# A change to a kernel

A Trainium2 kernel in raw Bass. Each change is traced through the code before it is run; then its result is given, and at the end why.

## The inputs

The reference program's inputs, by name, type and shape:

~~~text
x: float32 [32, 256, 256]
ctx_1024: float32 [32, 256, 256]
L0_xattn_wq: float32 [256, 256]
L0_xattn_bq: float32 [256]
L0_xattn_wk: float32 [256, 256]
L0_xattn_bk: float32 [256]
L0_xattn_wv: float32 [256, 256]
L0_xattn_bv: float32 [256]
L0_xattn_wo: float32 [256, 256]
L0_xattn_bo: float32 [256]
L0_ffn_Wg: float32 [8, 256]
L0_ffn_W1: float32 [8, 512, 256]
L0_ffn_b1: float32 [8, 512]
L0_ffn_A1: float32 [8, 16, 256]
L0_ffn_B1: float32 [8, 512, 16]
L0_ffn_W2: float32 [8, 256, 512]
L0_ffn_b2: float32 [8, 256]
L0_ffn_A2: float32 [8, 16, 512]
L0_ffn_B2: float32 [8, 256, 16]
L0_ffn_W3: float32 [8, 512, 256]
L0_ffn_b3: float32 [8, 512]
L0_ffn_A3: float32 [8, 16, 256]
L0_ffn_B3: float32 [8, 512, 16]
~~~

## The kernel

This version passes the check below. Parts that the changes do not touch are left out, as marked.

~~~python
from contextlib import ExitStack
import concourse.bass as bass
from concourse import mybir
F32 = mybir.dt.float32
BF16 = mybir.dt.bfloat16
U32 = mybir.dt.uint32
I32 = mybir.dt.int32
ALU = mybir.AluOpType
ACT = mybir.ActivationFunctionType
AX_X = mybir.AxisListType.X
P = 128
D = 256
KC = D // P
HEADS = 16
DH = D // HEADS
HID = 512
MC = HID // P
EXPERTS = 8
RANK = 16
EPS = 1e-5
SCALE = DH ** -0.5
# ... lines 22 to 24 left out
REGION = TOKENS + TOK
# ... lines 26 to 28 left out
UNITS = 6
EARLY = UNITS
MAX_TILES = P - 1
LORA_A = 2 * D + HID
LORA = LORA_A + 2 * HID + D
LORA_K = 4 * RANK + 1
NB = 16
BT = 256
RING = 4
XR = 5
BANKS = 3
SLOTS = 32
# ... lines 41 to 48 stand in the diff
STEPS = range(-2, NB + 1)
FILLS = ((3, "sums", -1, 3), (6, "heads", -1, 1), (7, "keys", 2, 0), (8, "out", -1, 1), (9, "max", 0, 1),
# ... lines 51 to 55 left out
SCATTERS = (7, 10, 16, 18, 21, 24, 26, 29)
LAST_SCATTERS = (16, 18, 20, 22, 24, 26, 28, 30)
# ... lines 58 to 67 left out
def plan():
# ... lines 69 to 75 left out
    for i, fill in enumerate(order):
# ... lines 77 to 79 left out
    return place, {fill: i + 1 for i, fill in enumerate(halved)}
def program(nc, dram):
    with ExitStack() as ctx:
        sb = lambda n, s, d: ctx.enter_context(nc.sbuf_tensor(n, s, d))
        pb = lambda n, s, d: ctx.enter_context(nc.psum_tensor(n, s, d))
        sem = lambda n: ctx.enter_context(nc.semaphore(n))
# ... lines 86 to 90 left out
        ct_lo = [sb(f"ct_lo{k}", [P, KC, TOK], BF16) for k in range(2)]
        xt = {h: sb(f"xt_{h}", [P, KC, TOK], BF16) for h in ("hi", "lo")}
# ... lines 93 to 99 stand in the diff
        negmax = [sb(f"negmax{k}", [HEADS, 2, BT], BF16) for k in range(2)]
        sums_t = [sb(f"sums_t{k}", [P, 2, BT], F32) for k in range(2)]
        inverse = sb("inverse", [P, 2, 16], F32)
        heads_n = [sb(f"heads_n{k}", [P, 2, HEADS, DH], F32) for k in range(2)]
# ... lines 104 to 109 left out
        ident, ones = sb("ident", [P, P], F32), sb("ones", [P, P], F32)
# ... lines 111 to 141 left out
        before = sb("before", [P, P], BF16)
# ... lines 143 to 149 left out
        earlier = sb("earlier", [P, EXPERTS + 1, EXPERTS], F32)
# ... lines 151 to 159 left out
        head_shift = sb("head_shift", [P, 1], F32)
        tile_row_at = sb("tile_row_at", [P, 1], I32)
# ... lines 162 to 169 stand in the diff
        x1_stored = [sem(f"x1_stored{k}") for k in range(XR)]
# ... lines 171 to 179 left out
        lora_stored = sem("lora_stored")
        gate_loaded = sem("gate_loaded")
# ... lines 182 to 187 stand in the diff
        low_ready = sem("first_low_ready")
# ... lines 189 to 201 left out
        unstacked = [[sem(f"unstacked{k}_{side}") for side in ("q", "k")] for k in range(2)]
        stacked = [sem(f"stacked{k}") for k in range(RING)]
        max_stacked = [sem(f"max_stacked{k}") for k in range(RING)]
        st_ready = sem("st_ready")
        exp_done = sem("exp_done")
        s_ready = sem("s_ready")
        max_done = sem("max_done")
        pv_done = sem("pv_done")
# ... lines 210 to 217 left out
        table_ready = sem("table_ready")
# ... lines 219 to 225 stand in the diff
        CONST = 9
# ... lines 227 to 234 stand in the diff
        head_rows = [t.rearrange("p (n d) -> p n d", d=D)[:, FA * h:FA * h + FA]
# ... lines 236 to 242 stand in the diff
            xt=[xt[h][:, :, 0:FT] for h in ("hi", "lo")],
            silu=vals_f[2].rearrange("p (m t) -> p m t", t=FT), act_f=vals_f[3].rearrange("p (m t) -> p m t", t=FT),
            act=[ct_hi[k][:].rearrange("p c t -> p (c t)").rearrange("p (m t) -> p m t", t=FT) for k in range(2)],
            head_rows=head_rows, h_bank=[s_bank[0], s_bank[1], bank[0], bank[1]],
            y_bank=[pv_bank, st_bank[1]], x_bank=st_bank[0], low_bank=bank[2], last_use=last_use, bank_free=bank_free,
            ident=ident, ones=ones, number=number, padding=padding, tile_row=tile_row, tile_start=tile_start,
# ... lines 249 to 259 left out
        def fill_at(q, u):
# ... lines 261 to 263 left out
                return None
# ... lines 265 to 272 stand in the diff
        block = ctx.enter_context(nc.Block())
        @block.sync
        def _(sp):
            load_biases, load_lora, load_unit, rest = ex["sync"](sp)
            def load_x(p):
                k, turns = p % XR, p // XR
                if p == XR - 1:
                    sp.wait_ge(lora_lo_ready, 2)
                if turns:
                    sp.wait_ge(x1_stored[k], 32 * turns)
# ... lines 283 to 288 left out
            def unstack(p, side):
                name = ("queries", "keys")[side]
                for m in range(KC):
                    sp.wait_ge(*free((name, p, m)))
# ... lines 293 to 323 stand in the diff
                             padding[:, :, 0:D]).then_inc(pad_stored, 16)
                for at in [EXPERTS * REGION] + [FT * n for n in range(HEAD)]:
                    sp.dma_start(dram["rows"][at:at + FT].rearrange("(a p) d -> p a d", p=P),
# ... lines 327 to 337 stand in the diff
                for i, p in enumerate(HOMES):
                    sp.wait_ge(x1_stored[p % XR], 32 * (p // XR + 1))
                    sp.wait_ge(ln["r"]["done"], TT * (p + 1))
                    sp.dma_start(x[p % XR][:].rearrange("p a d -> p (a d)"),
# ... lines 342 to 349 stand in the diff
                        sp.wait_ge(x1_stored[p % XR], 32 * (p // XR + 1))
                for k in range(2):
                    sp.wait_ge(scattered[k], 16 * 2 * TT * len(range(k, NB - 3, 2)))
                sp.wait_ge(pv_done, 4 * (2 * NB - 2))
# ... lines 354 to 358 left out
            def load_second():
                for i, p in enumerate(HOMES):
                    sp.wait_ge(w_lo_ready, 2 * i + 2)
                    sp.dma_start(x[p % XR][:].rearrange("p a d -> p (a d)"),
                                 dram["w_units"][1][:, 2 * i:2 * i + 2].rearrange("p u n -> p (u n)"))\
                        .then_inc(w_loaded[1], 16)
# ... lines 365 to 383 left out
            sp.dma_start(gate_w[:], dram["wg"]).then_inc(gate_loaded, 16)
# ... lines 385 to 391 stand in the diff
                    load_x(q + 3)
                    load_ctx(q + 3)
                if on(q):
# ... lines 395 to 402 stand in the diff
                    load_head()
                if q == -2:
                    for side in (1, 0):
                        unstack(0, side)
                        restack(0, (side,))
                    sp.wait_ge(stacked[0], 16 * STACK_DMAS)
                    restack(1)
                elif on(q + 2):
# ... lines 411 to 416 left out
                if q == -1:
                    sp.wait_ge(lora_lo_ready, 2)
                    for g in range(4):
                        for cols, h in ((slice(0, LORA_A), g % 2), (slice(LORA_A, LORA), g // 2)):
                            sp.dma_start(dram["lora_stack"][g, :, cols], lora_b[h][:, cols])\
                                .then_inc(lora_stored, 16)
# ... lines 423 to 431 left out
            sp.wait_ge(pv_done, 8 * NB)
            load_lora(2)
            for u in range(UNITS):
# ... lines 435 to 440 left out
            rest(all_scattered)
        @block.gpsimd
        def _(pool):
            pool.memset(ones[:], 1.0).then_inc(const, 1)
            pool.memset(ones_b[:], 1.0).then_inc(const, 1)
            pool.memset(padding[:], 0.0).then_inc(const, 1)
            pool.wait_ge(const, 3)
            pool.affine_select(out=ident[:], in_=ones[:], compare_op=ALU.is_equal, fill=0.0, base=0,
                               pattern=[[-1, P]], channel_multiplier=1).then_inc(const, 1)
            pool.memset(power[:], -0.5).then_inc(const, 1)
            for k in range(RING):
                pool.memset(vals[k][:], 1.0).then_inc(vals_ones, 1)
            pool.affine_select(out=before[:], in_=ones_b[:], compare_op=ALU.is_gt, fill=0.0, base=0,
                               pattern=[[1, P]], channel_multiplier=-1).then_inc(const, 1)
            pool.iota(number[:], pattern=[[1, EXPERTS + 1]], base=0, channel_multiplier=0,
                      allow_small_or_imprecise_dtypes=True).then_inc(const, 1)
# ... lines 457 to 462 left out
            pool.iota(steps[:], pattern=[[0, EXPERTS], [FT, PARTS - 1]], base=FT, channel_multiplier=0,
                      allow_small_or_imprecise_dtypes=True)
            pool.iota(padding[:, :, ROW - 1], pattern=[[P, FA]], base=TOKENS, channel_multiplier=1,
                      allow_small_or_imprecise_dtypes=True).then_inc(const, 1)
            pool.wait_ge(const, 8)
            pool.tensor_copy(taken[:], base[:]).then_inc(const, 1)
            pool.wait_ge(const, CONST)
            send_padding, hidden_done, send, rest = ex["gpsimd"](pool)
            def split_gate():
# ... lines 472 to 475 left out
            def split_lora():
                pool.wait_ge(lora_loaded, 32)
                for part, (at, cols) in enumerate(LORA_COLS):
                    pool.tensor_copy(lora_b[0][:, cols], lora_f[part][:, at]).then_inc(lora_hi_ready, 1)
                    pool.wait_ge(lora_hi_ready, part + 1)
                    pool.tensor_tensor(lora_b[1][:, cols], lora_f[part][:, at], lora_b[0][:, cols], ALU.subtract)\
# ... lines 482 to 494 left out
            def residual(p):
# ... lines 496 to 498 left out
                for a in range(TT):
                    pool.tensor_tensor(x[p % XR][:, a, :], x[p % XR][:, a, :], bias_o[:], ALU.add)\
                        .then_inc(res_ready, 1)
            def pause(k, i):
                at = k * (2 * TT + 1) + i
                pool.tensor_tensor(hold_pool[:, at:at + 1], ones[:, 0:1], ones[:, 0:1], ALU.subtract)
# ... lines 505 to 509 left out
            def scatter(p, i):
                k = p % 2
                pool.indirect_dma_start(
                    out=dram["rows"], out_offset=bass.IndirectOffsetOnAxis(ap=slot[k][:, i:i + 1], axis=0),
# ... lines 514 to 520 stand in the diff
                if 0 <= q + 2 < NB:
# ... lines 522 to 538 left out
            pool.wait_ge(rows_loaded, 16 * HEAD)
# ... lines 540 to 546 stand in the diff
            for i in range(4):
# ... lines 548 to 571 left out
        def _(pe):
            pe.wait_ge(const, 4)
# ... lines 574 to 587 left out
            def project(out, n, m, src):
                pe.wait_ge(proj_lo, PROJ_ORDER.index(n) + 1)
                for c in range(KC):
                    ins = halves_matmul(pe, out[:], weights(n, c, slice(m * P, m * P + P)),
# ... lines 592 to 600 left out
            def values(out, p, n):
                for a in range(2):
                    tok = slice((2 * n + a) * P, (2 * n + a + 1) * P)
                    for c in range(KC):
                        ins = halves_matmul(pe, out[:, a * D:(a + 1) * D],
                                            (ct_hi[p % 2][:, c, tok], ct_lo[p % 2][:, c, tok]),
                                            weights(2, c, slice(0, D)), c == 0, c == KC - 1)
# ... lines 608 to 614 stand in the diff
            def sums(out, p, n):
                pe.wait_ge(sums_ready, 4 * p + n + 1)
                for half in range(2):
                    for i in range(2):
                        at = (2 * half + i) * P
                        ins = pe.transpose(out[:, at:at + P], sums_t[n % 2][:, i, half * P:(half + 1) * P], ident[:])
                return ins
            def heads(out, p, n):
                for i in range(2):
                    pe.wait_ge(*free(("sums", p, 2 * n + i)))
                for c in range(KC):
                    for a in range(2):
                        ins = pe.transpose(out[:, c * BT + a * P:c * BT + (a + 1) * P],
# ... lines 628 to 630 left out
            def output(out, p, n):
                pe.wait_ge(*free(("heads", p, n)))
                for a in range(2):
                    tok = slice(a * P, (a + 1) * P)
# ... lines 635 to 654 left out
            def rank(out, p, n):
                pe.wait_ge(gate_step, p * GATE + 7)
                if p == 0:
                    pe.wait_ge(const, CONST)
# ... lines 659 to 666 left out
            def run(fill):
                b, n = place[fill]
                if n:
                    pe.wait_ge(bank_free[b], n)
# ... lines 671 to 725 stand in the diff
                for _ in range(times):
                    pe.matmul(out[:].rearrange("p n t -> p (n t)")[:, 0:P], ident[:], ones[:], start=True, stop=True)
            keep_warm(pv_bank, WARM["begin"])
            for q in STEPS[:-1]:
                for u in range(SLOTS):
                    if (q, u) == (-2, SLOTS - 1):
                        keep_warm(pv_bank, WARM["keys"])
                    if (q, u) == (-1, SLOTS - LEAD):
# ... lines 734 to 744 stand in the diff
                        run(fill_at(q, u))
                    if q == NB - 1 and u in MERGES:
                        update(MERGES[u])
# ... lines 748 to 754 stand in the diff
            pe.wait_ge(w_lo_ready, UNITS)
# ... lines 756 to 773 left out
            rest()
        @block.scalar
# ... lines 776 to 784 stand in the diff
                    act.wait_ge(*ready(("sums", (g - 2) // 4, (g - 2) % 4)))
                act.copy(sums_t[g % 2][:], pv_bank[:]).then_inc(sums_ready, 1)
            def high(fill):
# ... lines 788 to 790 left out
                if name == "turn":
                    act.copy(xt["hi"][:, n, :], out[:]).then_inc(half_ready, 1)
                elif name == "norm":
                    act.copy(rt["hi"][:, n, :], out[:]).then_inc(half_ready, 1)
                elif name == "heads":
                    act.copy(ht["hi"][:], out[:].rearrange("p (c t) -> p c t", t=BT)).then_inc(half_ready, 1)
                elif name == "max":
# ... lines 798 to 804 stand in the diff
                    if p and n == 0:
                        act.wait_ge(unstacked[(p - 1) % 2][side], 16 * ((p - 1) // 2 + 1))
                    act.activation(qk[:, side, 0, :, n, :], out[:].rearrange("p (b t) -> p b t", t=BT), ACT.Identity,
                                   bias=bias_qk[:, side, n:n + 1]).then_inc(half_ready, 1)
            def keep_values(fill):
                _, p, n = fill
                act.wait_ge(*ready(fill))
                if p < 2:
                    act.wait_ge(vals_ones, RING)
                act.copy(vals[(2 * p + n) % RING][:, :, :, 0:DH],
                         of(fill)[:].rearrange("p (a h d) -> p a h d", a=2, d=DH)).then_inc(free(fill)[0], 1)
            def split_ctx(p):
                act.wait_ge(ctx_loaded[p % 2], 16 * (p // 2 + 1))
                act.copy(ct_hi[p % 2][:], ctx_in[p % 2][:]).then_inc(ct_hi_ready, 1)
            def normalize(n, p, half):
                t, s = norms[n], ln[n]
                act.wait_ge(s["shift"], p + 1)
                if n == "r" and half == 0 and p > 1:
                    act.wait_ge(scattered[p % 2], 16 * 2 * TT * (p // 2))
                for a in (2 * half, 2 * half + 1):
                    out = xn[:, a, :] if n == "a" else row[p % 2][:, a, 0:D]
                    act.activation(out, x[p % XR][:, a, :], ACT.Identity, bias=t["shift"][:, a:a + 1],
                                   scale=t["rstd"][:, a:a + 1]).then_inc(s["done"], 1)
            def gate_exp(p):
                act.wait_ge(gate_step, p * GATE + 2)
# ... lines 830 to 837 stand in the diff
                act.copy(w0[:, 0, u * 512:u * 512 + 512], w_in[u]).then_inc(w_hi_ready, 1)
            ones_rows()
            def proj_high(n):
                act.wait_ge(proj_loaded[n], 16)
                act.copy(wq["hi"][:, n].rearrange("p c d -> p (c d)"), proj_in[n]).then_inc(proj_hi, 1)
# ... lines 843 to 845 left out
            for q in STEPS[:-1]:
                for u in range(SLOTS):
                    if (q, u) == (-2, 6):
                        act.wait_ge(bias_loaded, 48)
                    if (q, u) == (-2, 13):
                        for n in PROJ_ORDER[2:]:
                            proj_high(n)
                        act.copy(bias_v_hi[:], bias_v[:].unsqueeze(2).to_broadcast([P, KC, P])).then_inc(bias_v_ready, 1)
                    if (q, u) == (0, 0):
# ... lines 855 to 862 stand in the diff
                    if u == 0 and 0 < q + 2 < NB:
                        split_ctx(q + 2)
                    for half in range(2):
                        if u == (5 if q < 0 else (5, 8)[half]) and 0 <= q + 2 < NB:
                            normalize("a", q + 2, half)
# ... lines 868 to 874 left out
                    elif fill and fill[0] == "values":
# ... lines 876 to 878 left out
            high_rows, head_tile, rest = ex["scalar"](act)
# ... lines 880 to 895 left out
            rest()
        @block.vector
# ... lines 898 to 905 stand in the diff
                    ins = dve.bn_stats(t["stats"][:, a, :], x[p % XR][:, a, :])
                if last:
                    ins.then_inc(s["step"], 1)
            def scales(n, p):
# ... lines 910 to 918 left out
                dve.tensor_scalar(t["var_eps"][:], t["mean_var"][:, :, 1], EPS, None, ALU.add)
                dve.tensor_scalar(t["neg_mean"][:], t["mean_var"][:, :, 0], -1.0, None, ALU.mult)\
                    .then_inc(s["var"], 1)
            def low(fill):
# ... lines 923 to 937 left out
                else:
                    side = 1 if name == "keys" else 0
                    dve.scalar_tensor_tensor(out=qk[:, side, 1, :, n, :], in0=out[:].rearrange("p (b t) -> p b t", t=BT),
                                             scalar=bias_qk[:, side, n:n + 1], in1=qk[:, side, 0, :, n, :],
                                             op0=ALU.add, op1=ALU.subtract).then_inc(done, 1)
            def divide(fill):
# ... lines 944 to 947 left out
                dve.reciprocal(inverse[:, n % 2], out[:, DH::32]).then_inc(inverse_ready, 1)
                dve.wait_ge(inverse_ready, g + 1)
                h = 8 * (n % 2)
                dve.tensor_tensor(heads_n[n // 2][:, :, h:h + 8, :],
                                  out[:].rearrange("p (a h d) -> p a h d", a=2, d=32)[:, :, :, 0:DH],
                                  inverse[:, n % 2].rearrange("p (a h) -> p a h", a=2).unsqueeze(3)
                                  .to_broadcast([P, 2, 8, DH]), ALU.mult).then_inc(free(fill)[0], 1)
# ... lines 955 to 990 left out
            def weigh(p):
                k = p % 2
                done(dve.tensor_tensor(weight[:], top[:, :, 0:2],
                                       top_inv[:].unsqueeze(2).to_broadcast([P, TT, 2]), ALU.mult), p, 8)
# ... lines 995 to 998 left out
                dve.tensor_scalar(token[:], token[:], float(TOK), None, ALU.add)
            def assign(fill):
                p, out = fill[1], of(fill)
                dve.wait_ge(*ready(fill))
                done(dve.tensor_tensor(place_f[:], by_expert(out[:, 0:TT * EXPERTS]),
                                       taken[:, 0:EXPERTS].unsqueeze(1).to_broadcast([P, TT, EXPERTS]), ALU.add), p, 10)
                dve.tensor_tensor(taken[:, 0:EXPERTS], out[:, TT * EXPERTS:(TT + 1) * EXPERTS],
                                  taken[:, 0:EXPERTS], ALU.add).then_inc(free(fill)[0], 1)
                done(dve.tensor_tensor(picked[:], picks[:], place_f[:].unsqueeze(2).to_broadcast(
                    [P, TT, 2, EXPERTS]), ALU.mult), p, 11)
                done(dve.tensor_reduce(slot_f[:], picked[:], AX_X, ALU.add), p, 12)
                done(dve.tensor_copy(slot[p % 2][:], slot_f[:].rearrange("p a n -> p (a n)")), p, 13)
                dve.sem_inc(slots_ready, 1)
# ... lines 1012 to 1018 stand in the diff
                dve.wait_ge(w_hi_ready, u + 1)
                dve.tensor_tensor(w0[:, 1, at], w_in[u], w0[:, 0, at], ALU.subtract).then_inc(w_lo_ready, 1)
# ... lines 1021 to 1027 stand in the diff
                n = PROJ_ORDER[i]
                dve.wait_ge(proj_hi, i + 1)
# ... lines 1030 to 1033 left out
            dve.wait_ge(const, CONST)
            for q in STEPS[:-1]:
                for u in range(SLOTS):
                    if (q, u) == (-2, 14):
# ... lines 1038 to 1040 left out
                        dve.tensor_tensor(bias_v_lo[:], bias_v[:].unsqueeze(2).to_broadcast([P, KC, P]), bias_v_hi[:],
# ... lines 1042 to 1055 left out
                    elif fill and fill[0] == "bias":
                        dve.wait_ge(*ready(fill))
                        dve.tensor_tensor(bias_o[:], of(fill)[:, 0:D], bias_o[:], ALU.add).then_inc(free(fill)[0], 1)
# ... lines 1059 to 1122 left out
            low_rows, head_tile, rest = ex["vector"](dve)
# ... lines 1124 to 1164 left out
def experts(dram, sb, sem, at):
    w, w_in, lora, b2, head_rows = at["w"], at["w_in"], at["lora"], at["b2"], at["head_rows"]
# ... lines 1167 to 1170 left out
    ident, ones, number, padding = at["ident"], at["ones"], at["number"], at["padding"]
# ... lines 1172 to 1184 left out
    const = sem("f_const")
    w_loaded = [sem(f"w_loaded{k}") for k in range(2)]
# ... lines 1187 to 1207 left out
    y_scattered = sem("y_scattered")
# ... lines 1209 to 1215 stand in the diff
    def later_tiles(engine, early_tile, tile):
# ... lines 1217 to 1224 left out
    def merged(e):
        return e * UNITS
    def loaded(e):
        return w_loaded[e % 2], (SECOND_LOADS + LOADS * ((e - 1) // 2) if e % 2 else LOADS * (e // 2))
# ... lines 1229 to 1236 left out
    def sync_program(sp):
        def pad(e, done):
            end = sp.value_load(at["row_end"][0:1, e:e + 1], min_val=0, max_val=EXPERTS * REGION)
# ... lines 1240 to 1254 left out
        def load_lora(e):
# ... lines 1256 to 1258 left out
            if e == 2:
                sp.wait_ge(at["first_lo"], UNITS)
            for g in range(4):
                sp.dma_start(lora[k][RANK * g:RANK * g + RANK, :], dram["lora_expert"][g, e])\
                    .then_inc(w_loaded[k], 16)
        def load_unit(e, u):
            sp.dma_start(w_in[e % 2][u], dram["w_units"][e][:, u]).then_inc(w_loaded[e % 2], 16)
# ... lines 1266 to 1275 left out
        def rest(all_scattered):
# ... lines 1277 to 1288 left out
    def gpsimd_program(pool):
        pool.iota(spare[:], pattern=[[1, 1]], base=TOKENS, channel_multiplier=1).then_inc(const, 1)
        pool.wait_ge(const, 1)
        pool.sem_inc(held, FA)
        def send_padding():
            pool.indirect_dma_start(
                out=dram["y"], out_offset=bass.IndirectOffsetOnAxis(ap=spare[:], axis=0),
                in_=padding[:, 0, 0:D], in_offset=None, compute_op=ALU.add).then_inc(y_scattered, 16)
        def hidden_done(T, m):
            pool.wait_ge(h_ready, T * MC + m + 1)
        def send(T):
            pool.wait_ge(y_scattered, T * (16 * FA) + 16)
            for a in range(FA):
                pool.wait_ge(held, T * FA + a + 1)
                pool.wait_ge(y_scaled, T * FA + FA + a + 1)
                pool.tensor_tensor(hold[:, a:a + 1], ones[:, 0:1], ones[:, 0:1], ALU.subtract).then_inc(held, 1)
                pool.indirect_dma_start(
                    out=dram["y"], out_offset=bass.IndirectOffsetOnAxis(ap=token[:, a:a + 1], axis=0),
                    in_=y_out[:, a, :], in_offset=None, compute_op=ALU.add).then_inc(y_scattered, 16)
        def rest():
# ... lines 1309 to 1314 left out
    def tensor_program(pe):
# ... lines 1316 to 1383 left out
        def rest():
# ... lines 1385 to 1388 left out
    def scalar_program(act):
        def high(T):
            act.wait_ge(xt_ready, T + 1)
            act.copy(xt_hi, x_bank[:]).then_inc(xt_hi_ready, 1)
# ... lines 1393 to 1400 left out
        def act_high(T, m):
            act.wait_ge(g_ready, T * MC + MC + m + 1)
            act.copy(act_hi[:, m, :], act_f[:, m, :]).then_inc(g_hi_ready, 1)
        def weights_high(e, u):
            act.wait_ge(sum_ready, merged(e - 1) + u + 1)
            act.copy(w[e % 2][:, 0, u * 512:u * 512 + 512], w_in[e % 2][u]).then_inc(w_hi_ready, 1)
# ... lines 1407 to 1421 left out
        def outer(T):
            act.wait_ge(gate_ready, T * GATE_STEPS + GATE_STEPS)
            for a in range(FA):
# ... lines 1425 to 1427 left out
                act.activation(y_out[:, a, :], y_sum[:, a, :], ACT.Copy,
                               scale=gate[:, a:a + 1]).then_inc(y_scaled, 1)
# ... lines 1430 to 1443 left out
        def rest():
# ... lines 1445 to 1447 left out
    def vector_program(dve):
# ... lines 1449 to 1458 left out
        def product(T, e, m):
            dve.wait_ge(silu_ready, T * MC + m + 1)
            dve.scalar_tensor_tensor(out=act_f[:, m, :], in0=bank_of(T, m),
                                     scalar=b13[:, e, 1, m:m + 1], in1=silu[:, m, :],
                                     op0=ALU.add, op1=ALU.mult).then_inc(g_ready, 1)
# ... lines 1464 to 1467 left out
        def gates(T, e):
# ... lines 1469 to 1476 left out
            dve.tensor_tensor(gate[:], first_pick[:], source[:, :, 0], ALU.add).then_inc(gate_ready, 1)
# ... lines 1478 to 1480 left out
        def add(e, u, bank):
# ... lines 1482 to 1484 left out
            dve.tensor_tensor(w_in[e % 2][u], bank, w_in[e % 2][u], ALU.add).then_inc(sum_ready, 1)
# ... lines 1486 to 1490 left out
        def tile(T, e, between=lambda n: None):
# ... lines 1492 to 1511 left out
            for a in range(FA):
                dve.wait_ge(y_ready, T * FA + a + 1)
                dve.tensor_tensor(y_sum[:, a, :], y_bank[a][:, 0, :], b2[e], ALU.add).then_inc(y_read, 1)
# ... lines 1515 to 1526 left out
        def early_tile(T, e, n):
            def between(m):
                if m == 1 and e + 1 < EXPERTS:
                    add(e + 1, n, low_bank[:])
# ... lines 1531 to 1533 left out
        def rest():
# ... lines 1535 to 1539 left out
        return low, head_tile, rest
    return dict(sync=sync_program, gpsimd=gpsimd_program, tensor=tensor_program, scalar=scalar_program,
                vector=vector_program, w_loaded=w_loaded, rows_loaded=rows_loaded, head_meta=head_meta)
def build(nc, ins, out):
    tokens = lambda a: a.rearrange("b s d -> (b s) d").rearrange("(q a p) d -> q p a d", a=TT, p=P)
    scratch = lambda n, s, d: nc.dram_tensor(n, s, d, kind="Internal").ap()
    dram = dict(ins)
    dram["x"] = tokens(ins["x"])
# ... lines 1548 to 1556 stand in the diff
    program(nc, dram)
def lay_out(inputs):
# ... lines 1559 to 1567 left out
    by_row = np.array([(2 * h + m) * DH + j for m in range(KC) for j in range(DH) for h in range(HEADS // 2)])
    order = {"q": by_row, "k": by_row, "v": np.arange(D), "o": np.arange(D)}
    a["w_qkvo"] = np.stack([rows(arr(f"L0_xattn_w{n}"))[:, :, order[n]].reshape(P, KC * D) for n in "qkvo"])
    a["bias_qk"] = np.ascontiguousarray(
        np.stack([arr("L0_xattn_bq")[by_row], arr("L0_xattn_bk")[by_row]]).reshape(2, KC, P).transpose(2, 0, 1))
# ... lines 1573 to 1590 left out
    ins = {n: nc.dram_tensor(f"in_{n}", a.shape, mybir.dt.from_np(a.dtype), kind="ExternalInput").ap()
           for n, a in arrays.items()}
# ... lines 1593 to 1597 left out
~~~

## The check

Each version is built for the chip and then run in the instruction-level simulator with its race detector on. The run must end, and the outputs must be finite and agree with the reference within bounds. A version can fail by a data race, a semaphore race, a deadlock, NaN or inf, wrong values, a read of memory that it has not written, or a refusal by the build. The simulator fills memory that was never written with NaN and refuses most reads of bytes that still belong to an earlier tile.

## Change 1, to the kernel above

~~~diff
--- before.py
+++ after.py
@@ -41,8 +41,14 @@
 HALF_SLOTS = SLOTS // 2
 LEAD = 24
 E_RING = 8
-STACK_DMAS = 8
-ROW_K = 4 * DH + 1
+PAIRS = HEADS // 2
+GROUP = P // 2
+BURSTS = SLOTS // 2
+HALF_BURSTS = BURSTS // 2
+E_BURSTS = E_RING // 2
+PARTS_HI = ((0, 1, 0), (0, 0, 1))
+STACK_DMAS = 2 * 2 * len(PARTS_HI[0])
+ROW_K = len(PARTS_HI[0]) * DH
 MAX_ROW = ROW_K
 COL_K = MAX_ROW + 2
 GATE = 13
@@ -93,7 +99,9 @@
         rt = {h: sb(f"rt_{h}", [P, KC, TOK], BF16) for h in ("hi", "lo")}
         ht = {h: sb(f"ht_{h}", [P, KC, BT], BF16) for h in ("hi", "lo")}
         qk = sb("qk", [P, 2, 2, 2, KC, BT], BF16)
-        stack = [sb(f"stack{k}", [P, 2, HEADS, BT], BF16) for k in range(RING)]
+        stack = [sb(f"stack{k}", [P, 2, PAIRS, BT], BF16) for k in range(RING)]
+        ew = [sb(f"ew{k}", [P, 2, UNITS * 512], BF16) for k in range(2)]
+        lora_of = [sb(f"lora{k}", [P, LORA], BF16) for k in range(2)]
         vals = [sb(f"vals{k}", [P, 2, HEADS, 32], F32) for k in range(RING)]
         expo = sb("expo", [P, E_RING, 2, BT], F32)
         maxes = sb("maxes", [P, 4, HEADS], F32)
@@ -162,8 +170,10 @@
         tile_row = sb("tile_row", [1, P], I32)
         tile_start = sb("tile_start", [P, EXPERTS + 1], I32)
         row_end = sb("row_end", [P, EXPERTS + 1], I32)
-        st_bank = [pb(f"st_bank{k}", [P, 2, BT], F32) for k in range(2)]
-        s_bank = [pb(f"s_bank{k}", [P, 2, BT], F32) for k in range(2)]
+        col_bank = pb("st_bank", [P, 2, 2, BT], F32)
+        row_bank = pb("s_bank", [P, 2, 2, BT], F32)
+        st_bank = [col_bank[:, k] for k in range(2)]
+        s_bank = [row_bank[:, k] for k in range(2)]
         pv_bank = pb("pv_bank", [P, 2, BT], F32)
         bank = [pb(f"bank{k}", [P, 512], F32) for k in range(BANKS)]
         x_loaded = [sem(f"x_loaded{k}") for k in range(XR)]
@@ -182,6 +192,7 @@
         const = sem("const")
         vals_ones = sem("vals_ones")
         stack_const = sem("stack_const")
+        lora_zero = sem("lora_zero")
         const_copied = [sem(f"const_copied{k}") for k in range(1, RING)]
         gate_split = sem("gate_split")
         first_loaded = sem("first_loaded")
@@ -219,7 +230,7 @@
         place, half_of = plan()
         fills_at = {s: (name, ahead, n) for s, name, ahead, n in FILLS}
         lora_f = (x[XR - 1][:].rearrange("p a d -> p (a d)"), expo[:, 4:7].rearrange("p s n d -> p (s n d)"))
-        lora_b = [stack[RING - 1][:, h].rearrange("p h t -> p (h t)") for h in range(2)]
+        lora_b = [ew[1][:, h, 0:LORA] for h in range(2)]
         LORA_COLS = ((slice(0, LORA_A), slice(0, LORA_A)), (slice(0, LORA - LORA_A), slice(LORA_A, LORA)))
         proj_in = [expo[:, n].rearrange("p s d -> p (s d)") for n in range(4)]
         PROJ_ORDER = (1, 0, 3, 2)
@@ -227,8 +238,7 @@
         HOMES = range(NB - XR, NB - XR + 3)
         w_in = [x[p % XR][:].rearrange("p a d -> p (a d)")[:, h * 512:h * 512 + 512]
                 for p in HOMES for h in range(2)]
-        w0 = stack[1][:].rearrange("p s h t -> p (s h t)")[:, 0:2 * UNITS * 512].rearrange("p (h n) -> p h n", h=2)
-        lora_of = [stack[0][:, k].rearrange("p h t -> p (h t)")[:, 0:LORA] for k in range(2)]
+        w0 = ew[0][:]
         lora_first = lora_of[0]
         vals_f = [vals[k][:].rearrange("p c h d -> p (c h d)") for k in range(RING)]
         xn_f = xn[:].rearrange("p a d -> p (a d)")
@@ -236,7 +246,7 @@
                      for t in (vals_f[0], vals_f[1], xn_f) for h in range(2)]
         last_use = [max(n for b, n in place.values() if b == k) + 1 for k in range(BANKS)]
         ex = experts(dram, sb, sem, dict(
-            w=[w0, stack[2][:].rearrange("p s h t -> p (s h t)")[:, 0:2 * UNITS * 512].rearrange("p (h n) -> p h n", h=2)],
+            w=[w0, ew[1][:]],
             w_in=[[expo[:, u].rearrange("p n t -> p (n t)") for u in range(UNITS)], w_in],
             lora=lora_of,
             b2=[ctx_in[e // 4][:].rearrange("p c t -> p (c t)")[:, (e % 4) * D:(e % 4) * D + D] for e in range(EXPERTS)],
@@ -265,8 +275,8 @@
             name, ahead, n = fills_at[u]
             return (name, q + ahead, n) if 0 <= q + ahead < NB else None
         def row_slot(q, u):
-            r = q * SLOTS + u + LEAD
-            return r if 0 <= r < NB * SLOTS else None
+            r, odd = divmod(q * SLOTS + u + LEAD, 2)
+            return r if not odd and 0 <= r < NB * BURSTS else None
         def blocks(b):
             return b % RING, b // RING + 1
         w_loaded, rows_loaded, head_meta = ex["w_loaded"], ex["rows_loaded"], ex["head_meta"]
@@ -293,31 +303,32 @@
                 for n in range(2 if p > 1 else 0):
                     k, turns = blocks(2 * (p - 2) + n)
                     sp.wait_ge(stacked[k], 16 * STACK_DMAS * turns)
-                sp.dma_start(dram["qk"][p % 2][side], qk[:, side].rearrange("p h b c t -> p h b (c t)"))\
+                sp.dma_start(dram["qk"][p % 2][side], qk[:, side].rearrange("p h b c t -> p (h b c) t"))\
                     .then_inc(unstacked[p % 2][side], 16)
             def restack(b, sides=(1, 0)):
                 p, n = divmod(b, 2)
                 k, turns = blocks(b)
-                if b == RING - 1:
-                    sp.wait_ge(lora_stored, 16 * 8)
                 if b >= RING:
-                    sp.wait_ge(st_ready, (b - RING + 1) * HALF_SLOTS)
+                    sp.wait_ge(st_ready, (b - RING + 1) * HALF_BURSTS)
                 for side in sides:
+                    if b == 0 and side:
+                        sp.wait_ge(stack_const, 2)
+                    elif b < RING and side:
+                        sp.wait_ge(const_copied[b - 1], 32)
                     sp.wait_ge(unstacked[p % 2][side], 16 * (p // 2 + 1))
-                    for u in range(4):
-                        half = u % 2 if side else u // 2
-                        sp.dma_start(stack[k][DH * u:DH * u + DH, side].rearrange("p h t -> p (h t)"),
-                                     dram["qk_rows"][p % 2][side][half][n]).then_inc(stacked[k], 16)
+                    for c in range(KC):
+                        for u, half in enumerate(PARTS_HI[side]):
+                            at = GROUP * c + DH * u
+                            sp.dma_start(stack[k][at:at + DH, side].rearrange("p g t -> p (g t)"),
+                                         dram["qk_rows"][p % 2][side][half][n][c]).then_inc(stacked[k], 16)
             def stack_max(b):
                 k, turns = blocks(b)
                 sp.wait_ge(*free(("max", b // 2, b % 2)))
-                if b == 0:
-                    sp.wait_ge(stack_const, 2)
-                elif b < RING:
-                    sp.wait_ge(const_copied[b - 1], 32)
-                for n in range(2):
-                    sp.dma_start(stack[k][MAX_ROW + n:MAX_ROW + n + 1, 0], negmax[b % 2][:, n, :])\
-                        .then_inc(max_stacked[k], 16)
+                for c in range(KC):
+                    for n in range(2):
+                        at = GROUP * c + MAX_ROW + n
+                        sp.dma_start(stack[k][at:at + 1, 0], negmax[b % 2][PAIRS * c:PAIRS * c + PAIRS, n, :])\
+                            .then_inc(max_stacked[k], 16)
             def clear():
                 sp.wait_ge(const, CONST)
                 sp.dma_start(dram["y"][TOKENS:TOKENS + FT].rearrange("(a p) d -> p a d", p=P),
@@ -327,11 +338,11 @@
                                  padding[:]).then_inc(pad_stored, 16)
             def copy_const(k):
                 sp.wait_ge(stack_const, 2)
-                for side, end in ((0, ROW_K), (1, COL_K)):
-                    sp.dma_start(stack[k][ROW_K - 1:end, side], stack[0][ROW_K - 1:end, side])\
-                        .then_inc(const_copied[k - 1], 16)
+                for c in range(KC):
+                    at = GROUP * c + MAX_ROW
+                    sp.dma_start(stack[k][at:at + 2, 1], stack[0][at:at + 2, 1]).then_inc(const_copied[k - 1], 16)
             def load_first():
-                sp.wait_ge(st_ready, (2 * NB - 3) * HALF_SLOTS)
+                sp.wait_ge(lora_stored, 16 * 8)
                 for g in range(4):
                     sp.dma_start(lora_first[RANK * g:RANK * g + RANK, :], dram["lora_expert"][g, 0])\
                         .then_inc(first_loaded, 16)
@@ -342,8 +353,6 @@
                                  dram["w_units"][0][:, 2 * i:2 * i + 2].rearrange("p u n -> p (u n)"))\
                         .then_inc(first_loaded, 16)
                 load_lora(1)
-                sp.dma_start(lora_of[1][4 * RANK:LORA_K, :], lora_of[0][4 * RANK:LORA_K, :])\
-                    .then_inc(w_loaded[1], 16)
             def load_head():
                 for p in range(NB - 3):
                     if p >= NB - 3 - XR:
@@ -385,7 +394,7 @@
             for at, cols in LORA_COLS:
                 part = 0 if cols.start == 0 else 1
                 sp.dma_start(lora_f[part][:, at], dram["lora"][:, cols]).then_inc(lora_loaded, 16)
-            for k in (1, 2):
+            for k in range(1, RING):
                 copy_const(k)
             for q in STEPS:
                 if q > -2 and on(q + 3):
@@ -395,8 +404,6 @@
                     stack_max(2 * q + 1)
                 if q >= 0 and on(q + 1):
                     restack(2 * q + 3)
-                if q == 0:
-                    copy_const(3)
                 if on(q - 1):
                     store(q - 1, 1)
                 if q == NB - 1:
@@ -514,7 +521,7 @@
                     in_=row[k][:, i // 2, :], in_offset=None).then_inc(scattered[k], 16)
             def scatter_at(p, picks):
                 for i in picks:
-                    pool.wait_ge(st_ready, (p + 2) * SLOTS + SCATTERS[i] + 1)
+                    pool.wait_ge(st_ready, (p + 2) * BURSTS + SCATTERS[i] // 2 + 1)
                     pause(p % 2, i)
                     scatter(p, i)
             for q in STEPS[:-1]:
@@ -540,7 +547,7 @@
             pool.wait_ge(head_loaded, 16)
             slots_known(NB - 3)
             for i in range(2 * TT):
-                pool.wait_ge(st_ready, (NB - 1) * SLOTS + LAST_SCATTERS[i] + 1)
+                pool.wait_ge(st_ready, (NB - 1) * BURSTS + LAST_SCATTERS[i] // 2 + 1)
                 pause(1, i)
                 scatter(NB - 3, i)
             slots_known(NB - 2)
@@ -608,7 +615,7 @@
                 return ins
             def maxima(out, p, n):
                 b = 2 * p + n
-                pe.wait_ge(max_done, (b + 1) * HALF_SLOTS)
+                pe.wait_ge(max_done, (b + 1) * HALF_BURSTS)
                 for a in range(2):
                     ins = pe.transpose(out[0:HEADS, a * P:(a + 1) * P], maxes[:, (2 * b + a) % 4, :], ident[:])
                 return ins
@@ -671,55 +678,57 @@
                 name, p, i = fill
                 kinds[name](bank[b], p, i).then_inc(bank_ready[b], 1)
             def row_scores(r):
-                b, u = divmod(r, HALF_SLOTS)
+                b, g = divmod(r, HALF_BURSTS)
                 k, turns = blocks(b)
-                if u == 0:
+                if g == 0:
                     pe.wait_ge(stacked[k], 16 * STACK_DMAS * turns)
+                if r:
+                    pe.wait_ge(max_done, r)
+                for a in range(2):
+                    for c in range(KC):
+                        at = slice(GROUP * c, GROUP * c + ROW_K)
+                        ins = pe.matmul(row_bank[:, c, a, :], stack[k][at, 0, g, a * P:(a + 1) * P],
+                                        stack[k][at, 1, g, :], start=True, stop=True)
+                ins.then_inc(s_ready, 1)
+            def col_scores(s):
+                b, g = divmod(s, HALF_BURSTS)
+                k, turns = blocks(b)
+                if g == 0:
+                    pe.wait_ge(max_stacked[k], 64 * turns)
                     if b == 0:
                         pe.wait_ge(stack_const, 2)
                     elif b < RING:
                         pe.wait_ge(const_copied[b - 1], 32)
-                if r > 1:
-                    pe.wait_ge(max_done, r - 1)
-                a, h0 = u // 8, 2 * (u % 8)
-                for n in range(2):
-                    ins = pe.matmul(s_bank[r % 2][:, n, :], stack[k][0:ROW_K, 0, h0 + n, a * P:(a + 1) * P],
-                                    stack[k][0:ROW_K, 1, h0 + n, :], start=True, stop=True)
-                ins.then_inc(s_ready, 1)
-            def col_scores(s):
-                b, u = divmod(s, HALF_SLOTS)
-                k, turns = blocks(b)
-                if u == 0:
-                    pe.wait_ge(max_stacked[k], 32 * turns)
-                if s > 1:
-                    pe.wait_ge(exp_done, s - 1)
-                i, c, hh = u // 4, (u // 2) % 2, u % 2
-                for n in range(2):
-                    h = 4 * i + 2 * hh + n
-                    ins = pe.matmul(st_bank[s % 2][:, n, :], stack[k][0:COL_K, 1, h, c * P:(c + 1) * P],
-                                    stack[k][0:COL_K, 0, h, :], start=True, stop=True)
+                if s:
+                    pe.wait_ge(exp_done, s)
+                for i in range(2):
+                    for c in range(KC):
+                        at = slice(GROUP * c, GROUP * c + COL_K)
+                        ins = pe.matmul(col_bank[:, c, i, :], stack[k][at, 1, g, i * P:(i + 1) * P],
+                                        stack[k][at, 0, g, :], start=True, stop=True)
                 ins.then_inc(st_ready, 1)
             def weighted(v):
                 b, i = divmod(v, 4)
-                pe.wait_ge(exp_done, 4 * v + 4)
+                pe.wait_ge(exp_done, 2 * v + 2)
                 if i == 0:
                     pe.wait_ge(*free(("values", b // 2, b % 2)))
                 if i % 2 == 0 and v:
                     pe.wait_ge(sums_ready, v // 2)
                 for c in range(2):
                     for g in range(4):
-                        s = (4 * v + 2 * c + g // 2) % E_RING
+                        at = 2 * ((2 * v + g // 2) % E_BURSTS) + g % 2
                         ins = pe.matmul(pv_bank[32 * g:32 * g + 32, i % 2, :], vals[b % RING][:, c, 4 * i + g, :],
-                                        expo[:, s, g % 2, :], start=c == 0, stop=c == 1, tile_position=(0, 32 * g))
+                                        expo[:, at, c, :], start=c == 0, stop=c == 1, tile_position=(0, 32 * g))
                 ins.then_inc(pv_done, 1)
             def update(u):
                 if u == 0:
+                    pe.wait_ge(lora_zero, 2)
                     pe.wait_ge(first_loaded, 16 * 7)
-                    pe.wait_ge(max_done, 2 * NB * HALF_SLOTS)
+                    pe.wait_ge(max_done, NB * BURSTS)
                 if u > 1:
                     pe.wait_ge(sum_ready, u - 1)
                 for lhs, rhs, out in lora_product(u):
-                    ins = pe.matmul(s_bank[u % 2][:].rearrange("p n t -> p (n t)")[:, out],
+                    ins = pe.matmul(s_bank[u % 2].rearrange("p n t -> p (n t)")[:, out],
                                     lora_first[0:LORA_K, lhs], lora_first[0:LORA_K, rhs], start=True, stop=True)
                 ins.then_inc(low_ready, 1)
             def keep_warm(out, times):
@@ -734,11 +743,11 @@
                         keep_warm(pv_bank, WARM["rows"])
                     if q == -1 and u >= SLOTS - LEAD and not fill_at(q, u):
                         keep_warm(pv_bank, WARM["slot"])
-                    if 0 <= q < NB:
-                        col_scores(q * SLOTS + u)
+                    if 0 <= q < NB and u % 2 == 0:
+                        col_scores(q * BURSTS + u // 2)
                     if row_slot(q, u) is not None:
                         row_scores(row_slot(q, u))
-                    v, rest = divmod(q * SLOTS + u - 5, 4)
+                    v, rest = divmod(q * SLOTS + u - 4, 4)
                     if rest == 0 and 0 <= v < NB * SLOTS // 4:
                         weighted(v)
                     if fill_at(q, u):
@@ -748,7 +757,7 @@
             turn, head_tile, rest = ex["tensor"](pe)
             last = NB - 1
             weighted(8 * NB - 1)
-            pe.wait_ge(exp_done, 2 * NB * HALF_SLOTS)
+            pe.wait_ge(exp_done, NB * BURSTS)
             keep_warm(st_bank[1], WARM["tail"])
             turn(0)
             pe.wait_ge(sum_ready, UNITS)
@@ -776,9 +785,10 @@
         def _(act):
             def exponentials(s):
                 act.wait_ge(st_ready, s + 1)
-                if s >= E_RING:
-                    act.wait_ge(pv_done, (s - E_RING) // 4 + 1)
-                act.activation(expo[:, s % E_RING], st_bank[s % 2][:], ACT.Exp, scale=SCALE).then_inc(exp_done, 1)
+                if s >= E_BURSTS:
+                    act.wait_ge(pv_done, (s - E_BURSTS) // 2 + 1)
+                at = 2 * (s % E_BURSTS)
+                act.activation(expo[:, at:at + 2], col_bank[:], ACT.Exp, scale=SCALE).then_inc(exp_done, 1)
             def copy_sums(g):
                 act.wait_ge(pv_done, 2 * g + 2)
                 if g > 1:
@@ -798,7 +808,7 @@
                     b = 2 * p + n
                     if b > 1:
                         k, turns = blocks(b - 2)
-                        act.wait_ge(max_stacked[k], 32 * turns)
+                        act.wait_ge(max_stacked[k], 64 * turns)
                     act.mul(negmax[b % 2][:, 0, :], out[0:HEADS, 0:BT], -1.0).then_inc(half_ready, 1)
                 elif name in ("keys", "queries"):
                     side = 1 if name == "keys" else 0
@@ -830,8 +840,8 @@
                 act.activation(scores[:], logits[:], ACT.Exp).then_inc(exp_ready, 1)
             def ones_rows():
                 act.wait_ge(const, 1)
-                act.copy(stack[0][ROW_K - 1:COL_K, 1],
-                         ones[ROW_K - 1:COL_K, 0:1].unsqueeze(2).to_broadcast([COL_K - ROW_K + 1, HEADS, BT]))\
+                act.copy(stack[0][DH * 2:COL_K, 1],
+                         ones[DH * 2:COL_K, 0:1].unsqueeze(2).to_broadcast([COL_K - DH * 2, PAIRS, BT]))\
                     .then_inc(stack_const, 1)
             def weights_high(u):
                 act.wait_ge(sum_ready, u + 1)
@@ -855,8 +865,8 @@
                         act.wait_ge(proj_lo, 4)
                     if (q, u) == (0, 4):
                         act.wait_ge(lora_lo_ready, 2)
-                    if 0 <= q < NB:
-                        exponentials(q * SLOTS + u)
+                    if 0 <= q < NB and u % 2 == 0:
+                        exponentials(q * BURSTS + u // 2)
                     g, rest = divmod(q * SLOTS + u - 10, 8)
                     if rest == 0 and 0 <= g < 4 * NB:
                         copy_sums(g)
@@ -898,8 +908,10 @@
         def _(dve):
             def row_max(r):
                 dve.wait_ge(s_ready, r + 1)
-                t, h0 = (r // 8) % 4, 2 * (r % 8)
-                dve.tensor_reduce(maxes[:, t, h0:h0 + 2], s_bank[r % 2][:], AX_X, ALU.max).then_inc(max_done, 1)
+                b, g = divmod(r, HALF_BURSTS)
+                t = 2 * (b % 2)
+                out = maxes[:, t:t + 2, :].rearrange("p a (c g) -> p c a g", c=KC)
+                dve.tensor_reduce(out[:, :, :, g], row_bank[:], AX_X, ALU.max).then_inc(max_done, 1)
             def moments(n, p, tiles, first, last):
                 t, s = norms[n], ln[n]
                 for a in tiles:
@@ -1012,7 +1024,7 @@
             def add(u):
                 dve.wait_ge(first_loaded, 16 * 7)
                 dve.wait_ge(low_ready, u + 1)
-                dve.tensor_tensor(w_in[u], s_bank[u % 2][:].rearrange("p n t -> p (n t)"), w_in[u], ALU.add)\
+                dve.tensor_tensor(w_in[u], s_bank[u % 2].rearrange("p n t -> p (n t)"), w_in[u], ALU.add)\
                     .then_inc(sum_ready, 1)
             def weights_low(u):
                 at = slice(u * 512, u * 512 + 512)
@@ -1021,7 +1033,9 @@
             def first_moments(p, tiles):
                 dve.wait_ge(x_loaded[p % XR], 16 * (p // XR + 1))
                 moments("a", p, tiles, tiles[0] == 0, tiles[-1] == TT - 1)
-            dve.memset(stack[0][ROW_K - 1:COL_K, 0], 0.0).then_inc(stack_const, 1)
+            dve.memset(stack[0][GROUP + DH * 2:GROUP + COL_K, 1], 1.0).then_inc(stack_const, 1)
+            for k in range(2):
+                dve.memset(lora_of[k][4 * RANK:LORA_K, :], 0.0).then_inc(lora_zero, 1)
             first_moments(0, range(TT))
             scales("a", 0)
             def proj_low(i):
@@ -1209,7 +1223,7 @@
     held = sem("f_held")
     GATE_STEPS = 5
     LOADS = 16 * (4 + UNITS)
-    SECOND_LOADS = 16 * (4 + 1 + UNITS // 2)
+    SECOND_LOADS = 16 * (4 + UNITS // 2)
     def bounds(engine, e):
         return [engine.value_load(at["tile_start"][0:1, e + n:e + n + 1], min_val=EARLY * n,
                                   max_val=MAX_TILES - EARLY + EARLY * n) for n in range(2)]
@@ -1548,9 +1562,9 @@
     dram["x1"] = tokens(out[0:TOKENS].rearrange("(b s) d -> b s d", b=2 * NB))
     dram["y"] = out
     dram["rows"] = scratch("expert_rows", [EXPERTS * REGION + TOK, ROW], F32)
-    qk = scratch("qk_scratch", [2, 2, 2, 2, P, KC * BT], BF16)
-    dram["qk"] = qk.rearrange("q s h b p x -> q s p h b x")
-    dram["qk_rows"] = qk.rearrange("q s h b (j g) x -> q s h b j (g x)", j=DH)
+    qk = scratch("qk_scratch", [2, 2, 2, 2, KC, P, BT], BF16)
+    dram["qk"] = qk.rearrange("q s h b c p t -> q s p (h b c) t")
+    dram["qk_rows"] = qk.rearrange("q s h b c (j g) t -> q s h b c j (g t)", j=DH)
     lora = scratch("lora_scratch", [4, EXPERTS * RANK, LORA], BF16)
     dram["lora_stack"] = lora
     dram["lora_expert"] = lora.rearrange("g (e r) x -> g e r x", e=EXPERTS)
~~~

### Trace

1. Hunks in order.
- Constants: PAIRS=8, GROUP=64, BURSTS=16, HALF_BURSTS=8, E_BURSTS=4, STACK_DMAS=12, ROW_K=48, MAX_ROW=48, COL_K=50.
- SBUF: `stack` halves; `ew` and `lora_of` are new. PSUM: `col_bank` and `row_bank` are two banks each.
- Semaphore `lora_zero`; aliases `lora_b`, `w0`, `w`, `lora_of`.
- `row_slot` serves even slots only.
- SP: `unstack`, `restack`, `stack_max`, `copy_const`, `load_first`; `copy_const(3)` moves earlier; the row copy in `load_first` goes.
- Pool: scatter pacing in bursts.
- PE: `maxima`, `row_scores`, `col_scores`, `weighted`, `update`, call slots.
- ACT: `exponentials`, the 64 count, `ones_rows`. DVE: `row_max`, `add`, memsets.
- SECOND_LOADS=112; DRAM `qk` layout.

2. Space. Old stacks: 4 x 16384 = 65536 B per partition. New: 4 x 8192 = 32768, `ew` 2 x 12288 = 24576, `lora` 2 x 4608 = 9216, together 66560. Growth is 1024 B; the total cannot be formed. PSUM: 2+2+1+3 = 8 banks, exactly full, with the two 4 KiB tensors allocated first on bank boundaries.

3. Does the DRAM layout carry the right heads? `by_row` places head 2h+m at chunk m, partition j*8+h. `qk[:, side, half, :, n, :]` keeps the chunk in its KC dimension. The new scratch is [q,s,h,b,c,P,t]; (h b c) merges, since the strides nest. `qk_rows` [..][half][n][c] is [16, 2048], the same as `stack[k][at:at+DH, side]` flattened. So stack rows 64c.. hold head 2g+c in pair g. Parts are query hi,lo,hi against key hi,hi,lo: three products, with lo*lo dropped from both scores and maxima. That is a tiny error.

4. Constant rows. ACT writes side 1 rows 32..49 of `stack[0]`; DVE writes rows 96..113. Starts 32 and 96 with 18 partitions stay within a quadrant. These overlap key-lo rows 32..47 and 96..111. Could the ones land after the data? `if b == 0 and side: sp.wait_ge(stack_const, 2)` precedes the DMA, and both writers increment that semaphore. `copy_const` reads and writes only rows 48,49 and 112,113, two DMAs, 32, which matches both waits. Issuing k=3 early is safe, because `lora_b` no longer lives in `stack[3]`.

5. Are all contraction rows written? Rows 0..47 and 64..111, both sides: 2 sides x 2 c x 3 = 12 DMAs, matching STACK_DMAS. Side 0 rows 48,49,112,113 come from `stack_max`, 4 DMAs, 64, matching PE and ACT. The deleted side 0 zeroing is unneeded: `row_scores` stops at 48 and `col_scores` waits for `max_stacked`. Ring reuse: restack(4) waits `st_ready` 8, the full block 0; restack(31) waits 28*8 = 224, the end of block 27. `stack_max` for a reused block reads `free(max)`, which follows that block's row scores and hence its restack.

6. Maxima. Burst g writes `row_bank[:, c, a]`; the reduce input is [P,c,a,256], the output view [P,c,a] at c*8+g. After the transpose the partition is c*8+g, and `negmax[8c:8c+8]` feeds group c, pair g. The slots t=2(b%2)+a equal `(2*b+a)%4`. Both a planes are now overwritten from the first burst of b+2, so is `maxima(b)` earlier? `max(q,1)` is at u=9 of q; block 2q+3 starts at u=24 of q. It is earlier on PE, and `s_ready` orders DVE behind it. The n=0 fill line is left out, but its block ends at u=22 and reuse starts at u=8 of the next step.

7. Single-buffered banks. `row_scores(r)` waits `max_done>=r`; `row_max(r)` waits `s_ready>=r+1`. Trip 0 has no wait, trip 1 waits 1, trip 255 waits 255. `col_scores(s)` and `exponentials(s)` pair the same way. Two-bank reads in one instruction: the Trainium skill (Advanced Engine Details) says trn2 allows reading multiple PSUM banks with a single instruction.

8. PE row tiles. Operands start at partitions 0 and 64, so these are two row tiles that may run together. The Trainium skill (PSUM) says different row tiles may not write one bank at once. Here c selects the row tile and also the bank: c=0 writes bank 0 of the pair, c=1 bank 1, each 256 fp32 run inside its bank. Two `start=True` matmuls in one bank clear only bits and neither accumulates later. The increment sits on the last matmul only; the Trainium skill (TensorE: Matmul & The Clock Gate) says matmuls complete in program order, so it covers all four.

9. Exponential ring. Burst s writes expo slots 2(s%4), 2(s%4)+1 as [head parity, key chunk, t]. `weighted(v)` needs head 4i+g: burst 8b+2i+g//2 = 2v+g//2, parity g%2, chunk c. The index matches; the wait is 2v+2. Reuse at s=4 waits `pv_done` 1; at s=255 it waits 126, freeing v=125, the user of bursts 250,251, matching s-4=251.

10. Can PE and ACT lock? `weighted(v)` is at slot 4v+4, and `col_scores(2v+1)` is at 4v+2. `col_scores(s)` at slot 2s needs exp(s-1), which needs weighted((s-5)//2), issued by slot 2s-6. `copy_sums(g)` at 8g+10 needs weighted(2g+1) at 8g+8; weighted(2g+2) comes at 8g+12. v=126 falls at 508; v=127 would be 512, outside the loop, and is issued once after it. Nothing closes a cycle.

11. Early expo aliases. s=0,1 write slots 0..3 after `proj_lo` 4 at (0,0). s=2 at u=4 writes 4,5, where `lora_f` part 1 lives; `act.wait_ge(lora_lo_ready, 2)` at (0,4) stands before the exponential.

12. LoRA and weights. `lora_b` in `ew[1]` is read by 8 DMAs; `load_first` waits `lora_stored` 128 before reading scratch DRAM, and the first expert's update and all later weight writes depend on its loads. `lora_of` and `ew[0]` have no earlier owner, so dropping the old `st_ready` wait leaves no reader behind. The x loads keep their `x1_stored` and `ln` waits.

13. Row 64 of `lora_of`. Old `stack[0]` side 0 row 64 was zero, and the removed DMA copied it to side 1. Now both are memset, `lora_zero` 2 is waited by PE in update 0, and later products are on PE too. The LoRA loads touch rows 0..63. SECOND_LOADS = 4 LoRA + 3 pairs = 7 DMAs, 112. `first_loaded` stays 4+3 = 7.

14. Pacing and tail. The largest pool wait is 15*16+15+1 = 256, the final `st_ready`. `update(0)` waits `max_done` 256; the last row burst is at q=15, u=6. `MERGES` is left out, but the last row burst was at u=7 before, so it arrives no later now. `x_bank` and `y_bank` follow `exp_done` 256. `h_bank` now holds slices where tensors stood; its consumers are left out.

15. Weighing. No printed line gives a stale count, a wrong head or an unordered access. The riskiest new access is the pair of row tiles writing `row_bank` and `col_bank`, closed by c choosing the bank as well as the partitions. Next is ones over key-lo rows, closed by the `stack_const` wait. What remains is 1 KiB of SBUF growth and unprinted users of the sliced banks. The forecast is that it passes.

Verdict before the run: it passes the check (chance of passing: 83 in 100).

### Result

The version passed the check. It also gave the right result on a Trainium2 chip.

## Why change 1 passed

A near version failed with a data race:

~~~text
RaceCondition: Serialization hazard (Pool instruction with Q7 core 4 writing SBUF partitions 64-79 then Pool instruction with Q7 core 0 writing SBUF partitions 64-79): the earlier instruction is Pool instruction #10 and engine Pool is only synchronized with Pool instructions through #7 when the current instruction issues; two Q7 cores both reading, or both writing, the same 16 SBUF partitions at the same time can corrupt data and hang the Pool engine (seen on trn2 hardware). Make the Pool engine wait for the earlier instruction's completion before it issues the current one.
Earlier instruction:
[cut]
~~~

From that version to this one (the hunks that bear on the fault; 2 others are left out):

~~~diff
--- before.py
+++ after.py
@@ -193,4 +193,5 @@
         vals_ones = sem("vals_ones")
         stack_const = sem("stack_const")
+        lora_zero = sem("lora_zero")
         const_copied = [sem(f"const_copied{k}") for k in range(1, RING)]
         gate_split = sem("gate_split")
@@ -234,5 +235,5 @@
         proj_in = [expo[:, n].rearrange("p s d -> p (s d)") for n in range(4)]
         PROJ_ORDER = (1, 0, 3, 2)
-        CONST = 11
+        CONST = 9
         HOMES = range(NB - XR, NB - XR + 3)
         w_in = [x[p % XR][:].rearrange("p a d -> p (a d)")[:, h * 512:h * 512 + 512]
@@ -457,6 +456,4 @@
                                pattern=[[-1, P]], channel_multiplier=1).then_inc(const, 1)
             pool.memset(power[:], -0.5).then_inc(const, 1)
-            for k in range(2):
-                pool.memset(lora_of[k][4 * RANK:LORA_K, :], 0.0).then_inc(const, 1)
             for k in range(RING):
                 pool.memset(vals[k][:], 1.0).then_inc(vals_ones, 1)
@@ -475,5 +472,5 @@
             pool.iota(padding[:, :, ROW - 1], pattern=[[P, FA]], base=TOKENS, channel_multiplier=1,
                       allow_small_or_imprecise_dtypes=True).then_inc(const, 1)
-            pool.wait_ge(const, CONST - 1)
+            pool.wait_ge(const, 8)
             pool.tensor_copy(taken[:], base[:]).then_inc(const, 1)
             pool.wait_ge(const, CONST)
@@ -726,4 +723,5 @@
             def update(u):
                 if u == 0:
+                    pe.wait_ge(lora_zero, 2)
                     pe.wait_ge(first_loaded, 16 * 7)
                     pe.wait_ge(max_done, NB * BURSTS)
@@ -1037,4 +1035,6 @@
                 moments("a", p, tiles, tiles[0] == 0, tiles[-1] == TT - 1)
             dve.memset(stack[0][GROUP + DH * 2:GROUP + COL_K, 1], 1.0).then_inc(stack_const, 1)
+            for k in range(2):
+                dve.memset(lora_of[k][4 * RANK:LORA_K, :], 0.0).then_inc(lora_zero, 1)
             first_moments(0, range(TT))
             scales("a", 0)
~~~

The easiest place to break is row 64 of `lora_of`. The LoRA loads fill only rows 0..63, but `update` contracts `lora_first[0:LORA_K]`, 65 rows. The passing line is `dve.memset(lora_of[k][4 * RANK:LORA_K, :], 0.0).then_inc(lora_zero, 1)`, and PE waits for `lora_zero` 2 before its first product.

The near version had the same two memsets on Pool, right after `pool.memset(power[:], -0.5)` with no wait between. Pool's Q7 cores are counted from the operand's start partition, so core 0 of a memset starting at partition 64 writes 64-79. In an instruction starting at 0, core 4 writes those partitions. The message names exactly that: core 4, then core 0, on 64-79. Its instruction #10 is likely the `power` memset, whose shape is not printed; synchronization through #7 fits `pool.wait_ge(const, 3)`.

The deciding rule comes from the message: Pool must wait for the earlier instruction when different cores write the same 16 partitions. On the Vector engine these writes involve no Q7 core. The `const` count loses those two increments, so 11 becomes 9 and the inner wait 10 becomes 8; the printed increments before `taken` sum to 8.

The trace in hindsight. Step 13 decided the place the near version broke: it found who writes row 64 and that `lora_zero` 2 orders it before PE. It did not ask why the writer is the Vector engine and not Pool, which is what the near version's failure turns on. Passing the check, build and simulator, settles there the doubts left to unprinted lines: the SBUF total in step 2, and in step 14 the placing of `MERGES` and the consumers of `h_bank`. The right result on a chip supports step 8, where c picks both the row tile and the bank.

To carry over. When initialisation moves to a new buffer starting at a nonzero partition, check which engine writes it. On Pool, count the Q7 cores from that start and look for a neighbouring Pool write to the same 16 partitions by another core with no wait between.
